# A change to a kernel

A Trainium2 kernel in Tile for eight cores. Each change is traced through the code before it is run; then its result is given, and at the end why.

## The inputs

From the reference program:

~~~python
kernel_name = 'mk_adaln_d1_jaxref_r4_3fd88b'
_drawn_inputs = setup_float32
def setup_float32(seed: int=0):
    np.random.seed(seed)
    _w = jnp.asarray
    def _L0_attn_setup():
        import jax, jax.numpy as jnp
        import numpy as np
        D_MODEL = 256
        NHEAD = 16
        D_K = D_MODEL // NHEAD
        MAX_REL = 256
        key = jax.random.key(0)
        ks = jax.random.split(key, 6)
        B, S = (4, 512)
        s = 1.0 / np.sqrt(D_MODEL)
        x = jax.random.normal(ks[0], (B, S, D_MODEL), dtype=jnp.float32)
        W_qkv = jax.random.normal(ks[1], (D_MODEL, 3 * D_MODEL), dtype=jnp.float32) * s
        b_qkv = jnp.zeros((3 * D_MODEL,), dtype=jnp.float32)
        W_out = jax.random.normal(ks[2], (D_MODEL, D_MODEL), dtype=jnp.float32) * s
        b_out = jnp.zeros((D_MODEL,), dtype=jnp.float32)
        rel_bias = jax.random.normal(ks[3], (2 * MAX_REL + 1, NHEAD), dtype=jnp.float32) * 0.02
        return {'x': x, 'W_qkv': W_qkv, 'b_qkv': b_qkv, 'W_out': W_out, 'b_out': b_out, 'rel_bias': rel_bias}
    _L0_attn_in = _L0_attn_setup()
    def _L0_ffn_setup():
        import jax, jax.numpy as jnp
        import numpy as np
        B, S, H, E, K, I = (4, 512, 256, 8, 2, 1024)
        GATE_EPS = 1e-06
        LN_EPS = 1e-05
        key = jax.random.key(0)
        k0, k1, k2, k3 = jax.random.split(key, 4)
        x = jax.random.normal(k0, (B, S, H), jnp.float32)
        gate_w = jax.random.normal(k1, (E, H), jnp.float32) * np.float32(np.sqrt(2.0 / (H + E)))
        expert_bias = jnp.zeros((E,), jnp.float32)
        w_up = jax.random.normal(k2, (E, I, H), jnp.float32) * np.float32(np.sqrt(2.0 / (H + I)))
        w_down = jax.random.normal(k3, (E, H, I), jnp.float32) * np.float32(np.sqrt(2.0 / (H + I)))
        return {'x': x, 'gate_w': gate_w, 'expert_bias': expert_bias, 'w_up': w_up, 'w_down': w_down}
    _L0_ffn_in = _L0_ffn_setup()
    _L0_c = _w((lambda *s: np.random.randn(*s).astype(np.float32) * 0.05)(8, 256))
    _L0_wmod = _w((lambda *s: np.random.randn(*s).astype(np.float32) * 0.05)(256, 6 * 256) * 256 ** (-0.5))
    _d = {'L0_attn_x': _L0_attn_in['x'], 'L0_attn_W_qkv': _L0_attn_in['W_qkv'], 'L0_attn_b_qkv': _L0_attn_in['b_qkv'], 'L0_attn_W_out': _L0_attn_in['W_out'], 'L0_attn_b_out': _L0_attn_in['b_out'], 'L0_attn_rel_bias': _L0_attn_in['rel_bias'], 'L0_ffn_gate_w': _L0_ffn_in['gate_w'], 'L0_ffn_expert_bias': _L0_ffn_in['expert_bias'], 'L0_ffn_w_up': _L0_ffn_in['w_up'], 'L0_ffn_w_down': _L0_ffn_in['w_down'], 'L0_c': _L0_c, 'L0_wmod': _L0_wmod}
    _x0 = _d['L0_attn_x']
    _d['L0_attn_x'] = jax.random.normal(jax.random.fold_in(jax.random.key(0), 1), (8, 512, 256), dtype=_x0.dtype)
    del _x0
    return _d
def setup_float32(seed=0):
    import zlib
    import numpy as np
    out = dict(_drawn_inputs(seed))
    spreads = {'L0_attn_b_qkv': (0.0, 0.1), 'L0_attn_b_out': (0.0, 0.1), 'L0_ffn_expert_bias': (0.0, 0.1)}
    factors = {'L0_attn_rel_bias': 62.397}
    for name, (base, spread) in spreads.items():
        noise = np.random.default_rng([zlib.crc32(name.encode()), seed]).standard_normal(out[name].shape)
        drawn = base * np.exp(spread * noise) if base else spread * noise
        out[name] = jnp.asarray(drawn.astype(out[name].dtype))
    for name, factor in factors.items():
        out[name] = (out[name] * factor).astype(out[name].dtype)
    return out
def setup_inputs():
    return {k: jnp.asarray(v).astype(jnp.bfloat16) for k, v in setup_float32(0).items()}
~~~

## The kernel

This version passes the check below. Parts that the changes do not touch are left out, as marked.

~~~python
import concourse.bass as bass
import concourse.tile as tile
from concourse import mybir
from concourse.masks import make_identity
from contextlib import ExitStack
BF = mybir.dt.bfloat16
F16 = mybir.dt.float16
F32 = mybir.dt.float32
I32 = mybir.dt.int32
U32 = mybir.dt.uint32
ALU = mybir.AluOpType
ACT = mybir.ActivationFunctionType
AX = mybir.AxisListType
EN = mybir.EngineType
def input_shard_spec():
    m = ("core_a", "core_b", "hbm")
    return {"L0_attn_x": (m, None, None), "L0_c": (m, None)}
def kernel(tc, ins, outs):
    nc = tc.nc
    x_d = ins["L0_attn_x"]
    out = outs[0]
    S, D, H = 512, 256, 16
    V, G, A, P = nc.vector, nc.gpsimd, nc.scalar, nc.tensor
    with (
        tc.sbuf_pool(name="const", bufs=1) as cp,
        tc.sbuf_pool(name="work", bufs=1) as wp,
        tc.tile_pool(name="dram", bufs=1, space=bass.MemoryType.DRAM) as dp,
    ):
# ... lines 29 to 32 left out
        rel_sb = cp.tile([128, 4, H], BF, name="rel_sb")
        x_sb = wp.tile([128, 4, D], BF, name="x_sb")
        cvec = cp.tile([128, 2], BF, name="cvec")
        wmod = cp.tile([128, 2, 1536], BF, name="wmod")
        rel_last = cp.tile([1, H], BF, name="rel_last")
        wqkv = cp.tile([128, 2, 768], BF, name="wqkv")
        bqkv = cp.tile([1, 768], BF, name="bqkv")
# ... lines 40 to 48 left out
        ident = cp.tile([128, 128], BF, name="ident")
        make_identity(nc, ident[:])
        ones = cp.tile([128, 512], BF, name="ones")
        V.memset(ones[:], 1.0)
        wqk = cp.tile([128, 2, 2, H, 32], BF, name="wqk")
        V.memset(wqk[:], 0.0)
        bqk = cp.tile([1, 2, H, 32], BF, name="bqk")
        V.memset(bqk[:], 0.0)
        epst = cp.tile([128, 1], F32, name="epst")
        V.memset(epst[:], 1e-5)
        v_sb = ap.tile([128, 4, H, 17], BF, name="v_sb")
        G.memset(v_sb[:, :, :, 16:17], 1.0)
        tri = cp.tile([128, 128], BF, name="tri")
        G.affine_select(out=tri[:], in_=ones[:, 0:128], pattern=[[1, 128]], compare_op=ALU.is_ge, fill=0.0, base=0, channel_multiplier=-1)
        bout = cp.tile([1, D], BF, name="bout")
        G.dma_start(out=bout[:], in_=ins["L0_attn_b_out"].rearrange("(o n) -> o n", o=1))
        ebias = cp.tile([8, 1], BF, name="ebias")
        G.dma_start(out=ebias[:], in_=ins["L0_ffn_expert_bias"].rearrange("(n o) -> n o", o=1))
        gate_n = cp.tile([8, D], BF, name="gate_n")
        G.dma_start(out=gate_n[:], in_=ins["L0_ffn_gate_w"][:, :])
        wout = cp.tile([128, 2, D], BF, name="wout")
        G.dma_start(out=wout[:], in_=ins["L0_attn_W_out"].rearrange("(t p) n -> p t n", p=128))
        io512 = cp.tile([128, 512], F16, name="io512")
        G.iota(io512[:], pattern=[[1, 512]], base=1, channel_multiplier=0, allow_small_or_imprecise_dtypes=True)
        io8 = cp.tile([128, 8], F32, name="io8")
        G.iota(io8[:], pattern=[[1, 8]], base=0, channel_multiplier=0, allow_small_or_imprecise_dtypes=True)
        identf = cp.tile([8, 8], F32, name="identf")
        onesf = cp.tile([8, 128], F32, name="onesf")
        G.memset(onesf[:], 1.0)
        rec = wp.tile([128, 4, 2, 2], F32, name="rec")
        for k in range(2):
            G.iota(rec[:, :, k, 0:1], pattern=[[128, 4], [1, 1]], base=1, channel_multiplier=1, allow_small_or_imprecise_dtypes=True)
        zrow = cp.tile([128, 16], F32, name="zrow")
        G.memset(zrow[:], 0.0)
        rec_d = [dp.tile([1024, 2], F32, name=f"rec_d{k}") for k in range(8)]
        ext_d = dp.tile([2, H, 1024], BF, name="ext_d")
        ext = cp.tile([H, 2, 1024], BF, name="ext")
        toep = ap.tile([128, H, 896], BF, name="toep")
        modr = cp.tile([128, 4, D], F32, name="modr")
        hT = ap.tile([128, 2, S], BF, name="hT")
        hTr = ap.tile([128, 2, S], BF, name="hTr")
        qk = ap.tile([128, 2, 4, S], BF, name="qk")
        bcol = cp.tile([128, 8], F32, name="bcol")
        xT = ap.tile([128, 2, S], BF, name="xT")
        o_nat = ap.tile([128, 4, D], BF, name="o_nat")
        oT = ap.tile([128, 2, S], BF, name="oT")
        psp = es.enter_context(tc.psum_pool(name="psS", bufs=3))
        psa = es.enter_context(tc.psum_pool(name="psA", bufs=2))
        def big(shape, dt=F32, name="big"):
            return psp.tile(shape, dt, name=name, tag="s")
        def small(shape, dt=F32, name="small"):
            return psa.tile(shape, dt, name=name, tag="a")
        pwm = big([128, 512], name="pwm")
        def warm(n):
            for _ in range(n):
                P.matmul(pwm[:], lhsT=ones[:, 0:128], rhs=ones[:], start=True, stop=True)
        warm(5)
        peA, peB = small([H, 512], name="peA"), small([H, 512], name="peB")
        pev = peA[:].rearrange("h (p t) -> h p t", t=4)
        P.matmul(peB[:, 0:255], lhsT=rel_sb[0:1, 0, :], rhs=ones[0:1, 0:255], start=True, stop=True)
        P.matmul(peB[:, 255:512], lhsT=rel_last[:], rhs=ones[0:1, 0:257], start=True, stop=True)
        for t in range(4):
            P.matmul(pev[:, :, t], lhsT=rel_sb[:, t, :], rhs=ident[:], start=True, stop=True)
        sc = cp.tile([128, 2], F32, name="sc")
        sch = cp.tile([128, 2], BF, name="sch")
        scl = cp.tile([128, 2], BF, name="scl")
        A.activation(ext[:, 0, 0:255], peB[:, 0:255], ACT.Exp)
        A.activation(ext[:, 0, 767:1024], peB[:, 255:512], ACT.Exp)
        A.activation(ext[:, 0, 255:767], peA[:], ACT.Exp)
        nc.sync.dma_start(out=ext_d[0], in_=ext[:, 0, :])
        A.activation(sc[:], cvec[:], ACT.Exp, scale=-1.0)
        def load_toep(h0):
            src = bass.AP(tensor=ext_d.tensor, offset=ext_d[(h0 % 4) // 2, h0:h0 + 1, 0:1].offset, ap=[[1, 128], [1024, 2], [1, 896]])
            nc.sync.dma_start(out=toep[:, h0:h0 + 2, :], in_=src)
        load_toep(0)
        def rstd(mv, name):
            ln = wp.tile([128, 4], F32, name=name + "_ln")
            rs = wp.tile([128, 4], F32, name=name + "_rs")
            A.activation(ln[:], mv[:, :, 1], ACT.Ln, bias=epst[:])
            A.activation(rs[:], ln[:], ACT.Exp, scale=-0.5)
            return rs
        st1 = wp.tile([128, 4, 6], F32, name="st1")
        mv1 = wp.tile([128, 4, 2], F32, name="mv1")
        for t in range(4):
            V.bn_stats(out=st1[:, t, :], in_=x_sb[:, t, :])
        for t in range(4):
            V.bn_aggr(out=mv1[:, t, :], in_=st1[:, t, :])
        rs1 = rstd(mv1, "ln1")
        nmr1 = wp.tile([128, 4], F32, name="nmr1")
        xn = ap.tile([128, 4, D], BF, name="xn")
        V.tensor_copy(ext[:, 1, 0:255], peB[:, 0:255])
        V.tensor_copy(ext[:, 1, 767:1024], peB[:, 255:512])
        V.tensor_copy(ext[:, 1, 255:767], peA[:])
        nc.sync.dma_start(out=ext_d[1], in_=ext[:, 1, :])
        load_toep(2)
        V.scalar_tensor_tensor(out=nmr1[:], in0=mv1[:, :, 0], scalar=-1.0, in1=rs1[:], op0=ALU.mult, op1=ALU.mult)
        for t in range(2):
            V.tensor_scalar(out=xn[:, t, :], in0=x_sb[:, t, :], scalar1=mv1[:, t, 0:1], scalar2=rs1[:, t:t + 1], op0=ALU.subtract, op1=ALU.mult)
        for t in range(2, 4):
            A.activation(xn[:, t, :], x_sb[:, t, :], ACT.Identity, scale=rs1[:, t:t + 1], bias=nmr1[:, t:t + 1])
        V.tensor_scalar(out=sc[:], in0=sc[:], scalar1=1.0, scalar2=None, op0=ALU.add)
        V.reciprocal(sc[:], sc[:])
        V.tensor_tensor(out=sc[:], in0=sc[:], in1=cvec[:], op=ALU.mult)
        V.tensor_copy(sch[:], sc[:])
        V.tensor_tensor(out=scl[:], in0=sc[:], in1=sch[:], op=ALU.subtract)
        modc = cp.tile([128, 2, 2, 2], F32, name="modc")
        def mod_cols(x):
            pc = small([128, 4], name="pc")
            for i in range(4):
                k = 0
                c = 6 * x + i
                for t in range(2):
                    for s_ in (sch, scl):
                        P.matmul(pc[:, i:i + 1], lhsT=wmod[:, t, c * 128:(c + 1) * 128], rhs=s_[:, t:t + 1], start=(k == 0), stop=(k == 3))
                        k += 1
            V.tensor_copy(modc[:, x], pc[:].rearrange("p (y z) -> p y z", y=2))
            V.tensor_scalar(out=modc[:, x, 1, :], in0=modc[:, x, 1, :], scalar1=1.0, scalar2=None, op0=ALU.add)
        warm(5)
        mod_cols(0)
        warm(2)
        V.tensor_copy(wqk[:, :, :, :, 0:16], wqkv[:, :, 0:512].rearrange("p t (s h d) -> p t s h d", s=2, h=H))
        V.tensor_copy(bqk[:, :, :, 0:16], bqkv[:, 0:512].rearrange("p (s h d) -> p s h d", s=2, h=H))
        pT = [big([128, S], BF, name=f"pT{kh}") for kh in range(2)]
        for kh in range(2):
            for t in range(4):
                P.transpose(pT[kh][:, t * 128:(t + 1) * 128], xn[:, t, kh * 128:(kh + 1) * 128], ident[:])
        hTrv = hTr[:].rearrange("p k (t j) -> p k t j", t=4)
        pTr = [p_[:].rearrange("p (t j) -> p t j", t=4)[:, :, ::-1] for p_ in pT]
        for o_, i_ in ((hT[:, 0, :], pT[0][:]), (hTrv[:, 0], pTr[0])):
            V.tensor_scalar(out=o_, in0=i_, scalar1=modc[:, 0, 1, 0:1], scalar2=modc[:, 0, 0, 0:1], op0=ALU.mult, op1=ALU.add)
        for o_, i_ in ((hT[:, 1, :], pT[1][:]), (hTrv[:, 1], pTr[1])):
            A.activation(o_, i_, ACT.Identity, scale=modc[:, 0, 1, 1:2], bias=modc[:, 0, 0, 1:2])
# ... lines 181 to 187 left out
        bvT = cp.tile([128, 2], BF, name="bvT")
        V.tensor_copy(bvT[:], pb[:, 8:10])
        wqkf = wqk[:].rearrange("p t s h d -> p t (s h d)")
        def qk_half(g, s):
            pq = small([128, S], name="pq")
            c0 = (s * 4 + g) * 128
            for kh in range(2):
                P.matmul(pq[:], lhsT=wqkf[:, kh, c0:c0 + 128], rhs=(hT, hTr)[s][:, kh, :], start=(kh == 0), stop=(kh == 1))
            if s == 0:
                V.tensor_scalar(out=qk[:, 0, g, :], in0=pq[:], scalar1=bcol[:, g:g + 1], scalar2=0.25, op0=ALU.add, op1=ALU.mult)
            else:
                V.tensor_scalar(out=qk[:, 1, g, :], in0=pq[:], scalar1=bcol[:, 4 + g:5 + g], scalar2=None, op0=ALU.add)
        def qk_first():
            pq = [big([128, S], name=f"pq{s_}") for s_ in range(2)]
            for s in range(2):
                c0 = s * 512
                for kh in range(2):
                    P.matmul(pq[s][:], lhsT=wqkf[:, kh, c0:c0 + 128], rhs=(hT, hTr)[s][:, kh, :], start=(kh == 0), stop=(kh == 1))
            V.tensor_scalar(out=qk[:, 0, 0, :], in0=pq[0][:], scalar1=bcol[:, 0:1], scalar2=0.25, op0=ALU.add, op1=ALU.mult)
            A.activation(qk[:, 1, 0, :], pq[1][:], ACT.Identity, bias=bcol[:, 4:5])
        def v_all():
            for i in range(2):
                pv = small([128, 2, D], name="pv")
                for a in range(2):
                    t = 2 * i + a
                    for kh in range(2):
                        P.matmul(pv[:, a, :], lhsT=hTr[:, kh, t * 128:(t + 1) * 128], rhs=wqkv[:, kh, 512:768], start=(kh == 0), stop=(kh == 1))
                V.tensor_copy(v_sb[:, 2 * i:2 * i + 2, :, 0:16], pv[:].rearrange("p t (h d) -> p t h d", h=H))
        nc.sync.dma_start(out=wmod[:, :, 512:1536], in_=wm_v[:, :, 512:1536])
        for h0 in range(4, 16, 2):
            load_toep(h0)
        wup = wp.tile([128, 8, 2, 1024], BF, name="wup")
        wdn = wp.tile([128, 8, 8, D], BF, name="wdn")
        for e in range(8):
            nc.sync.dma_start_transpose(out=wup[:, e], in_=ins["L0_ffn_w_up"][e])
            nc.sync.dma_start_transpose(out=wdn[:, e], in_=ins["L0_ffn_w_down"][e])
        scr = cp.tile([128, 2, 2, 128], BF, name="scr")
        sgn = cp.tile([128, 2, D], F32, name="sgn")
        mag = cp.tile([128, 2, D], F32, name="mag")
        woutg = cp.tile([128, 2, D], BF, name="woutg")
        boutg = cp.tile([1, D], BF, name="boutg")
        boutf = cp.tile([1, D], F32, name="boutf")
        gp = cp.tile([8, D], F32, name="gp")
        gs = cp.tile([8, D], F32, name="gs")
        gm = cp.tile([8, 4], F32, name="gm")
        gT = cp.tile([128, 2, 2, 8], BF, name="gT")
        GG = cp.tile([128, 2, 2, 8], BF, name="GG")
        woT = cp.tile([128, 2, D], BF, name="woT")
        boT = cp.tile([128, 2], BF, name="boT")
        bg = cp.tile([1, 2, 8], BF, name="bg")
        cst = cp.tile([128, 8], F32, name="cst")
        cdg = cp.tile([8, 8], F32, name="cdg")
        gcb = cp.tile([128, D], F32, name="gcb")
        gsb = cp.tile([128, D], F32, name="gsb")
        def prep0():
            for t in range(2):
                V.tensor_scalar(out=scr[:, t, 0, :], in0=ones[:, 0:128], scalar1=sch[:, t:t + 1], scalar2=None, op0=ALU.mult)
                V.tensor_scalar(out=scr[:, t, 1, :], in0=ones[:, 0:128], scalar1=scl[:, t:t + 1], scalar2=None, op0=ALU.mult)
        def prep0b(q):
            pr = small([128, 512], name="pr")
            k = 0
            for t in range(2):
                for v in range(2):
                    P.matmul(pr[:], lhsT=scr[:, t, v, :], rhs=wmod[:, t, 512 + q * 512:1024 + q * 512], start=(k == 0), stop=(k == 3))
                    k += 1
            V.tensor_copy(modr[:, 2 * q:2 * q + 2, :].rearrange("p a d -> p (a d)"), pr[:])
        def prep1():
            for i, r in enumerate((0, 3)):
                G.tensor_scalar(out=sgn[:, i, :], in0=modr[:, r, :], scalar1=0.0, scalar2=2.0, op0=ALU.is_ge, op1=ALU.mult)
# ... lines 257 to 260 left out
                if i == 0:
                    for t in range(2):
                        G.tensor_tensor(out=woutg[:, t, :], in0=wout[:, t, :], in1=modr[:, 0, :], op=ALU.mult)
                    G.tensor_tensor(out=boutf[:], in0=bout[:], in1=modr[0:1, 0, :], op=ALU.mult)
                    G.tensor_scalar(out=modr[:, 2, :], in0=modr[:, 2, :], scalar1=1.0, scalar2=None, op0=ALU.add)
                    G.tensor_tensor(out=gp[:], in0=gate_n[:], in1=modr[0:8, 2, :], op=ALU.mult)
                    G.tensor_tensor(out=gs[:], in0=gate_n[:], in1=modr[0:8, 1, :], op=ALU.mult)
            G.tensor_tensor(out=gcb[:], in0=modr[:, 3, :], in1=modr[:, 2, :], op=ALU.mult)
            G.tensor_tensor(out=gsb[:], in0=modr[:, 3, :], in1=modr[:, 1, :], op=ALU.mult)
            for k in range(8):
                G.dma_start(out=rec_d[k].rearrange("(p j) c -> p (j c)", p=128), in_=zrow[:])
        def prep2():
            V.tensor_reduce(out=gm[:, 0:1], in_=gp[:], axis=AX.X, op=ALU.add)
            V.tensor_scalar(out=gm[:, 0:1], in0=gm[:, 0:1], scalar1=1.0 / D, scalar2=None, op0=ALU.mult)
            V.tensor_scalar(out=gp[:], in0=gp[:], scalar1=gm[:, 0:1], scalar2=None, op0=ALU.subtract)
            V.tensor_reduce(out=gm[:, 1:2], in_=gs[:], axis=AX.X, op=ALU.add)
            V.tensor_tensor(out=gm[:, 1:2], in0=gm[:, 1:2], in1=ebias[:], op=ALU.add)
            V.tensor_copy(identf[:], ident[0:8, 0:8])
            V.tensor_scalar(out=cdg[:], in0=identf[:], scalar1=gm[:, 1:2], scalar2=None, op0=ALU.mult)
        def prep2b():
            pg = small([128, 32])
            for t in range(2):
                P.transpose(pg[:, t * 8:t * 8 + 8], gp[:, t * 128:(t + 1) * 128], identf[:])
            P.matmul(pg[:, 16:24], lhsT=onesf[:], rhs=cdg[:], start=True, stop=True)
            pgv = pg[:, 0:16].rearrange("p (t e) -> p t e", t=2)
            V.tensor_copy(gT[:, :, 0, :], pgv)
            V.tensor_tensor(out=gT[:, :, 1, :], in0=pgv, in1=gT[:, :, 0, :], op=ALU.subtract)
            V.tensor_copy(cst[:], pg[:, 16:24])
        def prep3():
            pw = small([128, 2, D], BF)
            for hc in range(2):
                for cc in range(2):
                    P.transpose(pw[:, hc, cc * 128:(cc + 1) * 128], woutg[:, cc, hc * 128:(hc + 1) * 128], ident[:])
            V.tensor_copy(woT[:], pw[:])
        def prep3b():
            pbv = small([1, D], name="pbv")
            for cc in range(2):
                P.matmul(pbv[:], lhsT=bvT[:, cc:cc + 1], rhs=woutg[:, cc, :], start=(cc == 0), stop=(cc == 1))
            V.tensor_tensor(out=boutg[:], in0=boutf[:], in1=pbv[:], op=ALU.add)
        def prep4a():
            pg = small([128, 48])
            for cc in range(2):
                k = 0
                for hc in range(2):
                    for v in range(2):
                        P.matmul(pg[:, cc * 8:cc * 8 + 8], lhsT=woT[:, hc, cc * 128:(cc + 1) * 128], rhs=gT[:, hc, v, :], start=(k == 0), stop=(k == 3))
                        k += 1
            for hc in range(2):
                P.matmul(pg[:, 40 + hc:41 + hc], lhsT=boutg[0:1, hc * 128:(hc + 1) * 128], rhs=ones[0:1, 0:1], start=True, stop=True)
            V.tensor_copy(boT[:], pg[:, 40:42])
            pgv = pg[:, 0:16].rearrange("p (t e) -> p t e", t=2)
            V.tensor_copy(GG[:, :, 0, :], pgv)
            V.tensor_tensor(out=GG[:, :, 1, :], in0=pgv, in1=GG[:, :, 0, :], op=ALU.subtract)
        def prep4b():
            pg = small([1, 8])
            k = 0
            for hc in range(2):
                for v in range(2):
                    P.matmul(pg[:], lhsT=boT[:, hc:hc + 1], rhs=gT[:, hc, v, :], start=(k == 0), stop=(k == 3))
                    k += 1
            V.tensor_copy(bg[:, 0, :], pg[:])
            V.tensor_tensor(out=bg[:, 1, :], in0=pg[:], in1=bg[:, 0, :], op=ALU.subtract)
        def prep5():
            px = small([128, 2, S], BF)
            for kh in range(2):
                for t in range(4):
                    P.transpose(px[:, kh, t * 128:(t + 1) * 128], x_sb[:, t, kh * 128:(kh + 1) * 128], ident[:])
            V.tensor_copy(xT[:], px[:])
        def o_transpose(c):
            po_ = small([128, S], BF)
            for t in range(4):
                P.transpose(po_[:, t * 128:(t + 1) * 128], o_nat[:, t, c * 128:(c + 1) * 128], ident[:])
            V.tensor_copy(oT[:, c, :], po_[:])
        side = {0: [lambda: qk_half(1, 0)], 1: [lambda: qk_half(1, 1), prep0], 2: [lambda: prep0b(0)], 3: [lambda: prep0b(1), prep1],
                4: [lambda: mod_cols(1)], 5: [lambda: qk_half(2, 0)], 6: [lambda: qk_half(2, 1)], 7: [prep2, prep3],
                8: [lambda: qk_half(3, 0)], 9: [lambda: qk_half(3, 1)], 10: [prep2b], 11: [prep5, prep3b], 12: [prep4a], 13: [prep4b],
                14: [lambda: plg_part(0)], 15: [lambda: plg_part(2)]}
        avs = [None] * 4
        def unit(u):
            g, kt, k = u // 8, (u // 2) % 4, u % 2
            return g, kt, (k if u // 2 in (0, 15) else 1 - k)
        def bias_mm(u, sp):
            g, kt, pr_ = unit(u)
            if pr_ == 1:
                for a in range(2):
                    h = 4 * g + 2 + a
                    P.matmul(sp[:, a, :], lhsT=ident[:], rhs=toep[:, h, 384 - 128 * kt:896 - 128 * kt], start=True, stop=False)
        def score_mm(u, sp):
            g, kt, pr_ = unit(u)
            for a in range(2):
                hh = 2 * pr_ + a
                pl_, ph_ = 32 * hh, 32 * hh + 32
                P.matmul(sp[:, a, :], lhsT=qk[pl_:ph_, 1, g, kt * 128:(kt + 1) * 128], rhs=qk[pl_:ph_, 0, g, :], start=(pr_ == 0), stop=True, tile_position=(pl_, 0))
        def scores(us):
            res = []
            for u in us:
                res.append(big([128, 2, S], name="sp"))
                bias_mm(u, res[-1])
            for u, sp in zip(us, res):
                score_mm(u, sp)
            return res
        def softexp(u, sp):
            g, kt, pr_ = unit(u)
            ex = ap.tile([128, 2, S], BF, name="ex", bufs=6)
            if pr_ == 1:
                A.activation(ex[:], sp[:], ACT.Exp)
            else:
                er = ap.tile([128, 2, S], BF, name="er", bufs=3)
                A.activation(er[:], sp[:], ACT.Exp)
                V.tensor_tensor(out=ex[:], in0=er[:], in1=toep[:, 4 * g:4 * g + 2, 384 - 128 * kt:896 - 128 * kt], op=ALU.mult)
            return ex
        def av_step(u, ex):
            g, kt, pr_ = unit(u)
            if u % 8 == 0:
                avs[g] = small([128, 4, 4, 17], name="av")
            av = avs[g]
            for a in range(2):
                hh = 2 * pr_ + a
                for t in range(4):
                    first = u % 8 == 0 and a == 0 and t == 0
                    P.matmul(av[:, t, hh, :], lhsT=ex[:, a, t * 128:(t + 1) * 128], rhs=v_sb[:, kt, 4 * g + hh, :],
                             start=first, stop=(kt == 3), skip_group_check=True)
            if u % 8 == 7:
                rc = ap.tile([128, 4, 4], F32, name="rc", bufs=2)
                V.reciprocal(rc[:], av[:, :, :, 16])
                V.tensor_tensor(out=o_nat[:, :, g * 64:(g + 1) * 64].rearrange("p t (h d) -> p t h d", h=4), in0=av[:, :, :, 0:16],
                                in1=rc[:].rearrange("p t (h o) -> p t h o", o=1).to_broadcast([128, 4, 4, 16]), op=ALU.mult)
                if g == 1:
                    o_transpose(0)
        po = [None, None]
        plg = None
        def plg_part(t0):
            nonlocal plg
            if t0 == 0:
                plg = small([128, 4, 8], name="plg")
            for t in range(t0, t0 + 2):
                for v in range(2):
                    P.matmul(plg[:, t, :], lhsT=ones[0:1, 0:128], rhs=bg[:, v, :], start=(t == 0 and v == 0), stop=False, skip_group_check=True)
                    for kh in range(2):
                        P.matmul(plg[:, t, :], lhsT=xT[:, kh, t * 128:(t + 1) * 128], rhs=gT[:, kh, v, :], start=False, stop=False, skip_group_check=True)
                    P.matmul(plg[:, t, :], lhsT=oT[:, 0, t * 128:(t + 1) * 128], rhs=GG[:, 0, v, :], start=False, stop=False, skip_group_check=True)
        def po_part(i):
            po[i] = big([128, 2, D], name=f"po{i}")
            for a in range(2):
                t = 2 * i + a
                P.matmul(po[i][:, a, :], lhsT=ident[:], rhs=x_sb[:, t, :], start=(a == 0), stop=False, skip_group_check=True)
                P.matmul(po[i][:, a, :], lhsT=ones[0:1, 0:128], rhs=boutg[:], start=False, stop=False, skip_group_check=True)
                P.matmul(po[i][:, a, :], lhsT=oT[:, 0, t * 128:(t + 1) * 128], rhs=woutg[:, 0, :], start=False, stop=False, skip_group_check=True)
        qk_first()
        sps = scores([0])
        v_all()
        sps += scores([1])
        last = None
        for i in range(16):
            nxt = scores([2 * i + 2, 2 * i + 3]) if i < 15 else None
            ex = [softexp(2 * i + k, sps[k]) for k in range(2)]
            if last is not None:
                av_step(2 * i - 1, last)
            for f in side.get(i, []):
                f()
            if i == 15:
                po_part(0)
            av_step(2 * i, ex[0])
            last = ex[1]
            if i == 15:
                po_part(1)
                av_step(31, last)
            sps = nxt
        o_transpose(1)
        for t in range(4):
            P.matmul(po[t // 2][:, t % 2, :], lhsT=oT[:, 1, t * 128:(t + 1) * 128], rhs=woutg[:, 1, :], start=False, stop=True, skip_group_check=True)
        for t in range(4):
            for v in range(2):
                P.matmul(plg[:, t, :], lhsT=oT[:, 1, t * 128:(t + 1) * 128], rhs=GG[:, 1, v, :], start=False, stop=(v == 1), skip_group_check=True)
        st2 = wp.tile([128, 4, 6], F32, name="st2")
        mv2 = wp.tile([128, 4, 2], F32, name="mv2")
        for t in range(4):
            V.bn_stats(out=st2[:, t, :], in_=po[t // 2][:, t % 2, :])
        for t in range(4):
            V.bn_aggr(out=mv2[:, t, :], in_=st2[:, t, :])
        rs2 = rstd(mv2, "ln2")
        nmr = wp.tile([128, 4], F32, name="nmr")
        lg = wp.tile([128, 4, 8], F32, name="lg")
        mx = wp.tile([128, 4, 8], F32, name="mx")
        ix = wp.tile([128, 4, 8], U32, name="ix")
        ixf = wp.tile([128, 4, 2], F32, name="ixf")
        m12 = wp.tile([128, 2, 4, 8], F32, name="m12")
        M = wp.tile([128, 4, 8], BF, name="M")
        zb = wp.tile([128, 4, D], BF, name="zb")
        x1 = wp.tile([128, 4, D], F32, name="x1")
        V.scalar_tensor_tensor(out=nmr[:], in0=mv2[:, :, 0], scalar=-1.0, in1=rs2[:], op0=ALU.mult, op1=ALU.mult)
        for t in range(4):
            A.activation(zb[:, t, :], po[t // 2][:, t % 2, :], ACT.Identity, scale=rs2[:, t:t + 1], bias=nmr[:, t:t + 1])
        el = wp.tile([128, 4, 8], F32, name="el")
        rsb = rs2[:].rearrange("p (t o) -> p t o", o=1).to_broadcast([128, 4, 8])
        V.tensor_tensor(out=lg[:], in0=plg[:], in1=rsb, op=ALU.mult)
        V.tensor_tensor(out=lg[:], in0=lg[:], in1=cst[:].rearrange("p (o e) -> p o e", o=1).to_broadcast([128, 4, 8]), op=ALU.add)
        for t in range(4):
            V.max(out=mx[:, t, :], in_=lg[:, t, :])
        G.tensor_tensor(out=el[:], in0=lg[:], in1=mx[:, :, 0:1].to_broadcast([128, 4, 8]), op=ALU.subtract)
        for t in range(4):
            V.max_index(out=ix[:, t, :], in_max=mx[:, t, :], in_values=lg[:, t, :])
# ... lines 463 to 466 left out
        V.tensor_tensor(out=M[:], in0=m12[:, 0], in1=m12[:, 1], op=ALU.add)
# ... lines 468 to 472 left out
        cnt = wp.tile([128, 8], F32, name="cnt")
        offi = wp.tile([128, 8], F32, name="offi")
        off0 = wp.tile([128, 8], F32, name="off0")
        reg_i = wp.tile([1, 16], I32, name="reg_i")
        rk = wp.tile([128, 4, 8], F32, name="rk")
        V.tensor_scalar(out=reg_i[:, 0:8], in0=prk[0:1, 4, :], scalar1=1.0, scalar2=None, op0=ALU.max)
        V.tensor_tensor(out=rk[:], in0=prk[:, 0:4, :], in1=M[:], op=ALU.mult)
        Pm = [None] * 8
        def build_P(e):
            Pm[e] = mp.tile([128, 4, 512], BF, name="Pm", bufs=2)
            for t in range(4):
                V.tensor_scalar(out=Pm[e][:, t, :], in0=io512[:], scalar1=rk[:, t, e:e + 1], scalar2=None, op0=ALU.is_equal)
        zs = wp.tile([128, 4], F32, name="zs")
        wsum = wp.tile([128, 4], F32, name="wsum")
        pos = wp.tile([128, 4, 8], F32, name="pos")
        pk = wp.tile([128, 2, 4, 8], F32, name="pk")
        pk2 = wp.tile([128, 2, 4, 8], F32, name="pk2")
        posf = wp.tile([128, 2, 4], F32, name="posf")
        posu = wp.tile([128, 2, 4], U32, name="posu")
        A.activation(el[:], el[:], ACT.Exp)
        A.preload_act_table_set("gelu_and_others")
        for i in range(2):
            A.copy(x1[:, 2 * i:2 * i + 2, :], po[i][:])
        es.close()
        mp = es.enter_context(tc.sbuf_pool(name="moe", bufs=1, reuse_waits="tile"))
        build_P(0)
        V.tensor_copy(cnt[:], prk[:, 4, :])
        psh, ash1, ash2 = [], [], []
        def load_counts(e0, e1):
            _, n = nc.values_load_multi_w_load_instructions(reg_i[0:1, e0:e1], engines=[EN.PE, EN.Activation], min_val=1, max_val=512,
                                                            skip_runtime_bounds_check_because="counts over 512 tokens")
            for e in range(e0, e1):
                psh.append(P.shape_register(e))
                P.move_shape([psh[e]], [[(1, n[e - e0])]])
                ash1.append(A.shape_register(2 * e))
                ash2.append(A.shape_register(2 * e + 1))
                A.move_shape([ash1[e], ash2[e]], [[(1, n[e - e0])], [(1, n[e - e0]), (512, 2)]])
        load_counts(0, 1)
        V.tensor_tensor_scan(out=offi[:], data0=cnt[:], data1=cnt[:], initial=0.0, op0=ALU.add, op1=ALU.bypass)
        V.tensor_tensor(out=off0[:], in0=offi[:], in1=cnt[:], op=ALU.subtract)
# ... lines 513 to 515 left out
        V.tensor_tensor(out=pos[:], in0=rk[:], in1=off0[:].rearrange("p (o e) -> p o e", o=1).to_broadcast([128, 4, 8]), op=ALU.add)
# ... lines 517 to 519 left out
        V.tensor_reduce(out=posf[:], in_=pk[:], axis=AX.X, op=ALU.add)
        V.tensor_scalar(out=posu[:], in0=posf[:], scalar1=-1.0, scalar2=None, op0=ALU.add)
        V.tensor_reduce(out=zs[:], in_=el[:], axis=AX.X, op=ALU.add)
        V.tensor_reduce(out=rec[:, :, :, 1].rearrange("p t k -> p k t"), in_=pk2[:], axis=AX.X, op=ALU.add)
        V.tensor_reduce(out=wsum[:], in_=rec[:, :, :, 1], axis=AX.X, op=ALU.add)
        V.scalar_tensor_tensor(out=wsum[:], in0=zs[:], scalar=1e-6, in1=wsum[:], op0=ALU.mult, op1=ALU.add)
        V.reciprocal(wsum[:], wsum[:])
        V.tensor_tensor(out=rec[:, :, :, 1], in0=rec[:, :, :, 1], in1=wsum[:].rearrange("p (t o) -> p t o", o=1).to_broadcast([128, 4, 2]), op=ALU.mult)
        recs = mp.tile([128, 8, 8, 2], F32, name="recs")
# ... lines 529 to 534 left out
        yT = mp.tile([128, 2, 1536], BF, name="yT")
        C = mp.tile([128, 8, 512], BF, name="C")
        recv_ = mp.tile([128, 8, 2], F32, name="recv_")
        base = mp.tile([128, 4, D], F32, name="base")
        zf = mp.tile([128, D], F32, name="zf", bufs=2)
        with tc.psum_pool(name="psu", bufs=2) as psu, tc.psum_pool(name="psx", bufs=1) as psx:
            pyT = [psx.tile([128, 512], F32, name=f"pyT{c}") for c in range(2)]
            for c in range(2):
                V.memset(pyT[c][:], 0.0)
            def gather(e, xg, half):
                for t in range(4):
                    P.matmul(xg[:, half, :].shape_from_register(psh[e]), lhsT=zb[:, t, half * 128:(half + 1) * 128],
                             rhs=Pm[e][:, t, :].shape_from_register(psh[e]), start=(t == 0), stop=(t == 3))
            def xg_out(e, xg):
                xs = mp.tile([128, 2, 512], BF, name="xs", bufs=2)
                for c in range(2):
                    A.activation(xs[:, c, :].shape_from_register(ash1[e]), xg[:, c, :].shape_from_register(ash1[e]), ACT.Identity,
                                 scale=modc[:, 1, 1, c:c + 1], bias=modc[:, 1, 0, c:c + 1])
                return xs
            def down(e, hm, q):
                c, ih = q // 2, q % 2
                for ic in range(4 * ih, 4 * ih + 4):
                    P.matmul(pyT[c][:].shape_from_register(psh[e]), lhsT=wdn[:, e, ic, c * 128:(c + 1) * 128],
                             rhs=hm[:, ic, :].shape_from_register(psh[e]), start=(ic == 0), stop=(ic == 7))
            def y_out(e, c, eng=None):
                if eng is A:
                    A.copy(yT[:, c, bass.ds(oreg[e], 512)], pyT[c][:])
                else:
                    V.tensor_copy(yT[:, c, bass.ds(oreg[e], 512)], pyT[c][:])
            def base_step(t):
                G.tensor_scalar(out=zf[:], in0=x1[:, t, :], scalar1=mv2[:, t, 0:1], scalar2=rs2[:, t:t + 1], op0=ALU.subtract, op1=ALU.mult)
                G.tensor_tensor(out=zf[:], in0=zf[:], in1=gcb[:], op=ALU.mult)
                G.tensor_tensor(out=zf[:], in0=zf[:], in1=gsb[:], op=ALU.add)
                G.tensor_tensor(out=base[:, t, :], in0=zf[:], in1=x1[:, t, :], op=ALU.add)
            xg = psx.tile([128, 2, 512], F32, name="xg")
# ... lines 570 to 574 left out
            for e in range(8):
                hm = mp.tile([128, 8, 512], BF, name="hm", bufs=2)
                xs_next = None
                if e + 1 < 8:
                    xg = psx.tile([128, 2, 512], F32, name="xg")
                for j in range(4):
                    pu = psu.tile([128, 2, 512], F32, name="pu")
# ... lines 582 to 613 left out
        y = mp.tile([128, 8, D], BF, name="y")
        mine = [mp.tile([128, D], BF, name=f"mine{t}") for t in range(4)]
        st3 = wp.tile([128, 4, 6], F32, name="st3")
        mv3 = wp.tile([128, 4, 2], F32, name="mv3")
        ln3 = wp.tile([128, 4], F32, name="ln3")
        rs3 = wp.tile([128, 4], F32, name="rs3")
        with tc.psum_pool(name="pst", bufs=2) as pst, tc.psum_pool(name="psc", bufs=1) as psc:
            for b in range(8):
                pt = pst.tile([128, D], BF, name="pt")
# ... lines 623 to 628 left out
            for t in range(4):
                pa = psc.tile([128, D], F32, name=f"pa{t}")
# ... lines 631 to 636 left out
                tmp = mp.tile([128, D], F32, name="tmp", bufs=2)
# ... lines 638 to 640 left out
        every = [mp.tile([128, 8, D], BF, name=f"every{t}") for t in range(4)]
# ... lines 642 to 650 left out
~~~

## The check

Each version is built for the chip and then run in the instruction-level simulator with its race detector on. The run must end, and the outputs must be finite and agree with the reference within bounds. A version can fail by a data race, a semaphore race, a deadlock, NaN or inf, wrong values, a read of memory that it has not written, or a refusal by the build. The simulator fills memory that was never written with NaN and refuses most reads of bytes that still belong to an earlier tile. Tile gives a tile its slot at its first write; tiles of one tag take their slots in the order in which the code first writes them, while other ready work may be reordered; a deadlock over slots is found when the kernel is built.

## Change 1, to the kernel above

~~~diff
--- before.py
+++ after.py
@@ -98,13 +98,14 @@
             return psp.tile(shape, dt, name=name, tag="s")
         def small(shape, dt=F32, name="small"):
             return psa.tile(shape, dt, name=name, tag="a")
-        pwm = big([128, 512], name="pwm")
+        pwm = small([128, 512], name="pwm")
         def warm(n):
             for _ in range(n):
                 P.matmul(pwm[:], lhsT=ones[:, 0:128], rhs=ones[:], start=True, stop=True)
         warm(5)
-        peA, peB = small([H, 512], name="peA"), small([H, 512], name="peB")
-        pev = peA[:].rearrange("h (p t) -> h p t", t=4)
+        pe_ = big([H, 2, 512], name="pe_")
+        peA, peB = pe_[:, 0, :], pe_[:, 1, :]
+        pev = peA.rearrange("h (p t) -> h p t", t=4)
         P.matmul(peB[:, 0:255], lhsT=rel_sb[0:1, 0, :], rhs=ones[0:1, 0:255], start=True, stop=True)
         P.matmul(peB[:, 255:512], lhsT=rel_last[:], rhs=ones[0:1, 0:257], start=True, stop=True)
         for t in range(4):
@@ -112,15 +113,14 @@
         sc = cp.tile([128, 2], F32, name="sc")
         sch = cp.tile([128, 2], BF, name="sch")
         scl = cp.tile([128, 2], BF, name="scl")
+        A.activation(sc[:], cvec[:], ACT.Exp, scale=-1.0)
         A.activation(ext[:, 0, 0:255], peB[:, 0:255], ACT.Exp)
         A.activation(ext[:, 0, 767:1024], peB[:, 255:512], ACT.Exp)
-        A.activation(ext[:, 0, 255:767], peA[:], ACT.Exp)
+        A.activation(ext[:, 0, 255:767], peA, ACT.Exp)
         nc.sync.dma_start(out=ext_d[0], in_=ext[:, 0, :])
-        A.activation(sc[:], cvec[:], ACT.Exp, scale=-1.0)
         def load_toep(h0):
-            src = bass.AP(tensor=ext_d.tensor, offset=ext_d[(h0 % 4) // 2, h0:h0 + 1, 0:1].offset, ap=[[1, 128], [1024, 2], [1, 896]])
+            src = bass.AP(tensor=ext_d.tensor, offset=ext_d[0 if h0 < 4 else (h0 % 4) // 2, h0:h0 + 1, 0:1].offset, ap=[[1, 128], [1024, 2], [1, 896]])
             nc.sync.dma_start(out=toep[:, h0:h0 + 2, :], in_=src)
-        load_toep(0)
         def rstd(mv, name):
             ln = wp.tile([128, 4], F32, name=name + "_ln")
             rs = wp.tile([128, 4], F32, name=name + "_rs")
@@ -136,21 +136,16 @@
         rs1 = rstd(mv1, "ln1")
         nmr1 = wp.tile([128, 4], F32, name="nmr1")
         xn = ap.tile([128, 4, D], BF, name="xn")
-        V.tensor_copy(ext[:, 1, 0:255], peB[:, 0:255])
-        V.tensor_copy(ext[:, 1, 767:1024], peB[:, 255:512])
-        V.tensor_copy(ext[:, 1, 255:767], peA[:])
-        nc.sync.dma_start(out=ext_d[1], in_=ext[:, 1, :])
-        load_toep(2)
+        V.tensor_scalar(out=sc[:], in0=sc[:], scalar1=1.0, scalar2=None, op0=ALU.add)
+        V.reciprocal(sc[:], sc[:])
+        V.tensor_tensor(out=sc[:], in0=sc[:], in1=cvec[:], op=ALU.mult)
+        V.tensor_copy(sch[:], sc[:])
+        V.tensor_tensor(out=scl[:], in0=sc[:], in1=sch[:], op=ALU.subtract)
         V.scalar_tensor_tensor(out=nmr1[:], in0=mv1[:, :, 0], scalar=-1.0, in1=rs1[:], op0=ALU.mult, op1=ALU.mult)
         for t in range(2):
             V.tensor_scalar(out=xn[:, t, :], in0=x_sb[:, t, :], scalar1=mv1[:, t, 0:1], scalar2=rs1[:, t:t + 1], op0=ALU.subtract, op1=ALU.mult)
         for t in range(2, 4):
             A.activation(xn[:, t, :], x_sb[:, t, :], ACT.Identity, scale=rs1[:, t:t + 1], bias=nmr1[:, t:t + 1])
-        V.tensor_scalar(out=sc[:], in0=sc[:], scalar1=1.0, scalar2=None, op0=ALU.add)
-        V.reciprocal(sc[:], sc[:])
-        V.tensor_tensor(out=sc[:], in0=sc[:], in1=cvec[:], op=ALU.mult)
-        V.tensor_copy(sch[:], sc[:])
-        V.tensor_tensor(out=scl[:], in0=sc[:], in1=sch[:], op=ALU.subtract)
         modc = cp.tile([128, 2, 2, 2], F32, name="modc")
         def mod_cols(x):
             pc = small([128, 4], name="pc")
@@ -166,6 +161,12 @@
         warm(5)
         mod_cols(0)
         warm(2)
+        V.tensor_copy(ext[:, 1, 0:255], peB[:, 0:255])
+        V.tensor_copy(ext[:, 1, 767:1024], peB[:, 255:512])
+        V.tensor_copy(ext[:, 1, 255:767], peA)
+        nc.sync.dma_start(out=ext_d[1], in_=ext[:, 1, :])
+        load_toep(0)
+        load_toep(2)
         V.tensor_copy(wqk[:, :, :, :, 0:16], wqkv[:, :, 0:512].rearrange("p t (s h d) -> p t s h d", s=2, h=H))
         V.tensor_copy(bqk[:, :, :, 0:16], bqkv[:, 0:512].rearrange("p (s h d) -> p s h d", s=2, h=H))
         pT = [big([128, S], BF, name=f"pT{kh}") for kh in range(2)]
@@ -225,7 +226,8 @@
         sgn = cp.tile([128, 2, D], F32, name="sgn")
         mag = cp.tile([128, 2, D], F32, name="mag")
         woutg = cp.tile([128, 2, D], BF, name="woutg")
-        boutg = cp.tile([1, D], BF, name="boutg")
+        boutg = cp.tile([128, D], BF, name="boutg")
+        G.memset(boutg[:], 0.0)
         boutf = cp.tile([1, D], F32, name="boutf")
         gp = cp.tile([8, D], F32, name="gp")
         gs = cp.tile([8, D], F32, name="gs")
@@ -234,7 +236,8 @@
         GG = cp.tile([128, 2, 2, 8], BF, name="GG")
         woT = cp.tile([128, 2, D], BF, name="woT")
         boT = cp.tile([128, 2], BF, name="boT")
-        bg = cp.tile([1, 2, 8], BF, name="bg")
+        bg = cp.tile([128, 2, 8], BF, name="bg")
+        G.memset(bg[:], 0.0)
         cst = cp.tile([128, 8], F32, name="cst")
         cdg = cp.tile([8, 8], F32, name="cdg")
         gcb = cp.tile([128, D], F32, name="gcb")
@@ -271,11 +274,12 @@
                 G.dma_start(out=rec_d[k].rearrange("(p j) c -> p (j c)", p=128), in_=zrow[:])
         def prep2():
             V.tensor_reduce(out=gm[:, 0:1], in_=gp[:], axis=AX.X, op=ALU.add)
+            V.tensor_reduce(out=gm[:, 1:2], in_=gs[:], axis=AX.X, op=ALU.add)
+            V.tensor_copy(identf[:], ident[0:8, 0:8])
             V.tensor_scalar(out=gm[:, 0:1], in0=gm[:, 0:1], scalar1=1.0 / D, scalar2=None, op0=ALU.mult)
+            V.tensor_tensor(out=gm[:, 1:2], in0=gm[:, 1:2], in1=ebias[:], op=ALU.add)
+        def prep2c():
             V.tensor_scalar(out=gp[:], in0=gp[:], scalar1=gm[:, 0:1], scalar2=None, op0=ALU.subtract)
-            V.tensor_reduce(out=gm[:, 1:2], in_=gs[:], axis=AX.X, op=ALU.add)
-            V.tensor_tensor(out=gm[:, 1:2], in0=gm[:, 1:2], in1=ebias[:], op=ALU.add)
-            V.tensor_copy(identf[:], ident[0:8, 0:8])
             V.tensor_scalar(out=cdg[:], in0=identf[:], scalar1=gm[:, 1:2], scalar2=None, op0=ALU.mult)
         def prep2b():
             pg = small([128, 32])
@@ -296,7 +300,7 @@
             pbv = small([1, D], name="pbv")
             for cc in range(2):
                 P.matmul(pbv[:], lhsT=bvT[:, cc:cc + 1], rhs=woutg[:, cc, :], start=(cc == 0), stop=(cc == 1))
-            V.tensor_tensor(out=boutg[:], in0=boutf[:], in1=pbv[:], op=ALU.add)
+            V.tensor_tensor(out=boutg[0:1, :], in0=boutf[:], in1=pbv[:], op=ALU.add)
         def prep4a():
             pg = small([128, 48])
             for cc in range(2):
@@ -318,8 +322,8 @@
                 for v in range(2):
                     P.matmul(pg[:], lhsT=boT[:, hc:hc + 1], rhs=gT[:, hc, v, :], start=(k == 0), stop=(k == 3))
                     k += 1
-            V.tensor_copy(bg[:, 0, :], pg[:])
-            V.tensor_tensor(out=bg[:, 1, :], in0=pg[:], in1=bg[:, 0, :], op=ALU.subtract)
+            V.tensor_copy(bg[0:1, 0, :], pg[:])
+            V.tensor_tensor(out=bg[0:1, 1, :], in0=pg[:], in1=bg[0:1, 0, :], op=ALU.subtract)
         def prep5():
             px = small([128, 2, S], BF)
             for kh in range(2):
@@ -331,17 +335,19 @@
             for t in range(4):
                 P.transpose(po_[:, t * 128:(t + 1) * 128], o_nat[:, t, c * 128:(c + 1) * 128], ident[:])
             V.tensor_copy(oT[:, c, :], po_[:])
-        side = {0: [lambda: qk_half(1, 0)], 1: [lambda: qk_half(1, 1), prep0], 2: [lambda: prep0b(0)], 3: [lambda: prep0b(1), prep1],
-                4: [lambda: mod_cols(1)], 5: [lambda: qk_half(2, 0)], 6: [lambda: qk_half(2, 1)], 7: [prep2, prep3],
-                8: [lambda: qk_half(3, 0)], 9: [lambda: qk_half(3, 1)], 10: [prep2b], 11: [prep5, prep3b], 12: [prep4a], 13: [prep4b],
-                14: [lambda: plg_part(0)], 15: [lambda: plg_part(2)]}
+        side = {0: [lambda: qk_half(1, 0)], 1: [lambda: qk_half(1, 1)], 2: [prep0], 3: [lambda: prep0b(0)], 4: [lambda: prep0b(1), prep1],
+                5: [lambda: qk_half(2, 0)], 6: [lambda: qk_half(2, 1), lambda: mod_cols(1)], 7: [prep5],
+                9: [lambda: qk_half(3, 0)], 10: [lambda: qk_half(3, 1), prep2], 11: [prep2c, prep3], 12: [prep2b, prep3b], 13: [prep4a], 14: [prep4b],
+                15: [lambda: plg_part(0), lambda: plg_part(2)]}
         avs = [None] * 4
         def unit(u):
             g, kt, k = u // 8, (u // 2) % 4, u % 2
             return g, kt, (k if u // 2 in (0, 15) else 1 - k)
+        def plain(u):
+            return u >= 8 and unit(u)[2] == 1
         def bias_mm(u, sp):
             g, kt, pr_ = unit(u)
-            if pr_ == 1:
+            if plain(u):
                 for a in range(2):
                     h = 4 * g + 2 + a
                     P.matmul(sp[:, a, :], lhsT=ident[:], rhs=toep[:, h, 384 - 128 * kt:896 - 128 * kt], start=True, stop=False)
@@ -350,7 +356,7 @@
             for a in range(2):
                 hh = 2 * pr_ + a
                 pl_, ph_ = 32 * hh, 32 * hh + 32
-                P.matmul(sp[:, a, :], lhsT=qk[pl_:ph_, 1, g, kt * 128:(kt + 1) * 128], rhs=qk[pl_:ph_, 0, g, :], start=(pr_ == 0), stop=True, tile_position=(pl_, 0))
+                P.matmul(sp[:, a, :], lhsT=qk[pl_:ph_, 1, g, kt * 128:(kt + 1) * 128], rhs=qk[pl_:ph_, 0, g, :], start=not plain(u), stop=True, tile_position=(pl_, 0))
         def scores(us):
             res = []
             for u in us:
@@ -362,12 +368,12 @@
         def softexp(u, sp):
             g, kt, pr_ = unit(u)
             ex = ap.tile([128, 2, S], BF, name="ex", bufs=6)
-            if pr_ == 1:
+            if plain(u):
                 A.activation(ex[:], sp[:], ACT.Exp)
             else:
                 er = ap.tile([128, 2, S], BF, name="er", bufs=3)
                 A.activation(er[:], sp[:], ACT.Exp)
-                V.tensor_tensor(out=ex[:], in0=er[:], in1=toep[:, 4 * g:4 * g + 2, 384 - 128 * kt:896 - 128 * kt], op=ALU.mult)
+                V.tensor_tensor(out=ex[:], in0=er[:], in1=toep[:, 4 * g + 2 * pr_:4 * g + 2 * pr_ + 2, 384 - 128 * kt:896 - 128 * kt], op=ALU.mult)
             return ex
         def av_step(u, ex):
             g, kt, pr_ = unit(u)
@@ -387,7 +393,7 @@
                                 in1=rc[:].rearrange("p t (h o) -> p t h o", o=1).to_broadcast([128, 4, 4, 16]), op=ALU.mult)
                 if g == 1:
                     o_transpose(0)
-        po = [None, None]
+        po = None
         plg = None
         def plg_part(t0):
             nonlocal plg
@@ -395,17 +401,17 @@
                 plg = small([128, 4, 8], name="plg")
             for t in range(t0, t0 + 2):
                 for v in range(2):
-                    P.matmul(plg[:, t, :], lhsT=ones[0:1, 0:128], rhs=bg[:, v, :], start=(t == 0 and v == 0), stop=False, skip_group_check=True)
+                    P.matmul(plg[:, t, :], lhsT=ones[:, 0:128], rhs=bg[:, v, :], start=(t == 0 and v == 0), stop=False, skip_group_check=True)
                     for kh in range(2):
                         P.matmul(plg[:, t, :], lhsT=xT[:, kh, t * 128:(t + 1) * 128], rhs=gT[:, kh, v, :], start=False, stop=False, skip_group_check=True)
                     P.matmul(plg[:, t, :], lhsT=oT[:, 0, t * 128:(t + 1) * 128], rhs=GG[:, 0, v, :], start=False, stop=False, skip_group_check=True)
-        def po_part(i):
-            po[i] = big([128, 2, D], name=f"po{i}")
-            for a in range(2):
-                t = 2 * i + a
-                P.matmul(po[i][:, a, :], lhsT=ident[:], rhs=x_sb[:, t, :], start=(a == 0), stop=False, skip_group_check=True)
-                P.matmul(po[i][:, a, :], lhsT=ones[0:1, 0:128], rhs=boutg[:], start=False, stop=False, skip_group_check=True)
-                P.matmul(po[i][:, a, :], lhsT=oT[:, 0, t * 128:(t + 1) * 128], rhs=woutg[:, 0, :], start=False, stop=False, skip_group_check=True)
+        def po_part():
+            nonlocal po
+            po = big([128, 4, D], name="po")
+            for t in range(4):
+                P.matmul(po[:, t, :], lhsT=ident[:], rhs=x_sb[:, t, :], start=(t % 2 == 0), stop=False, skip_group_check=True)
+                P.matmul(po[:, t, :], lhsT=ones[:, 0:128], rhs=boutg[:], start=False, stop=False, skip_group_check=True)
+                P.matmul(po[:, t, :], lhsT=oT[:, 0, t * 128:(t + 1) * 128], rhs=woutg[:, 0, :], start=False, stop=False, skip_group_check=True)
         qk_first()
         sps = scores([0])
         v_all()
@@ -419,23 +425,22 @@
             for f in side.get(i, []):
                 f()
             if i == 15:
-                po_part(0)
+                po_part()
             av_step(2 * i, ex[0])
             last = ex[1]
             if i == 15:
-                po_part(1)
                 av_step(31, last)
             sps = nxt
         o_transpose(1)
         for t in range(4):
-            P.matmul(po[t // 2][:, t % 2, :], lhsT=oT[:, 1, t * 128:(t + 1) * 128], rhs=woutg[:, 1, :], start=False, stop=True, skip_group_check=True)
+            P.matmul(po[:, t, :], lhsT=oT[:, 1, t * 128:(t + 1) * 128], rhs=woutg[:, 1, :], start=False, stop=True, skip_group_check=True)
         for t in range(4):
             for v in range(2):
                 P.matmul(plg[:, t, :], lhsT=oT[:, 1, t * 128:(t + 1) * 128], rhs=GG[:, 1, v, :], start=False, stop=(v == 1), skip_group_check=True)
         st2 = wp.tile([128, 4, 6], F32, name="st2")
         mv2 = wp.tile([128, 4, 2], F32, name="mv2")
         for t in range(4):
-            V.bn_stats(out=st2[:, t, :], in_=po[t // 2][:, t % 2, :])
+            V.bn_stats(out=st2[:, t, :], in_=po[:, t, :])
         for t in range(4):
             V.bn_aggr(out=mv2[:, t, :], in_=st2[:, t, :])
         rs2 = rstd(mv2, "ln2")
@@ -450,7 +455,7 @@
         x1 = wp.tile([128, 4, D], F32, name="x1")
         V.scalar_tensor_tensor(out=nmr[:], in0=mv2[:, :, 0], scalar=-1.0, in1=rs2[:], op0=ALU.mult, op1=ALU.mult)
         for t in range(4):
-            A.activation(zb[:, t, :], po[t // 2][:, t % 2, :], ACT.Identity, scale=rs2[:, t:t + 1], bias=nmr[:, t:t + 1])
+            A.activation(zb[:, t, :], po[:, t, :], ACT.Identity, scale=rs2[:, t:t + 1], bias=nmr[:, t:t + 1])
         el = wp.tile([128, 4, 8], F32, name="el")
         rsb = rs2[:].rearrange("p (t o) -> p t o", o=1).to_broadcast([128, 4, 8])
         V.tensor_tensor(out=lg[:], in0=plg[:], in1=rsb, op=ALU.mult)
@@ -492,7 +497,7 @@
         A.activation(el[:], el[:], ACT.Exp)
         A.preload_act_table_set("gelu_and_others")
         for i in range(2):
-            A.copy(x1[:, 2 * i:2 * i + 2, :], po[i][:])
+            A.copy(x1[:, 2 * i:2 * i + 2, :], po[:, 2 * i:2 * i + 2, :])
         es.close()
         mp = es.enter_context(tc.sbuf_pool(name="moe", bufs=1, reuse_waits="tile"))
         build_P(0)
~~~

### Trace

**Step 1. The hunks in order.**
- `pwm` moves from `big` (psS, tag "s", 3 slots) to `small` (psA, tag "a", 2 slots). `peA`/`peB` become halves of one `big([H, 2, 512])`.
- The `sc` Exp moves before the `ext` Exps. `load_toep` selects plane 0 for `h0 < 4`, and `load_toep(0)` moves down.
- The `sc`/`sch`/`scl` chain moves up. The copies into `ext[:, 1]`, their store and `load_toep(0)`, `load_toep(2)` move below `warm(2)`.
- `boutg` and `bg` become 128 rows, zeroed by G, with row 0 written by V.
- `prep2` is split into `prep2` and `prep2c`, and `side` is rescheduled.
- `plain(u)` replaces `pr_ == 1`, and the `toep` slice gains `2 * pr_`.
- `po` becomes one `[128, 4, D]` tile. The ones matmuls use K=128.

**Step 2. PSUM sizes.** Tag "s" is sized by its largest tile, `[128, 2, 512]` F32 = 4096 B, two banks; 3 slots make 6 banks. `pe_` is 2 × 2048 B and `po` is 4 × 256 × 4 = 4096 B, so neither enlarges it. Tag "a": `pwm` is 2048 B, one bank; 2 slots make 2 banks. The total is 8 banks, which fits.

**Step 3. Does `pwm` starve tag "a"?** `pwm` takes one slot and `pc` in `mod_cols(0)` takes the other, freed by the V copy from `pc`. The last printed use of `pwm` is `warm(2)`. The next small tile, `pb`, lies in left-out lines and can take `pc`'s slot. `pq`, `pv` and `av` come later, when `pwm` can be released. Whether left-out lines call `warm` again is not visible. No printed line produces a cycle.

**Step 4. Tag "s" at the start.** `pe_`, `pT0` and `pT1` fill the three slots. `qk_first` then needs two more. `pe_` is last read by `V.tensor_copy(ext[:, 1, 255:767], peA)`, and the `pT` tiles by the `hT`/`hTr` evacuations. None of these reads needs `pq`, so the slots come free.

**Step 5. Contents of `pe_`.** `peB` fills bank 1, columns 0..254 and 255..511. The four strided `pev` matmuls fill bank 0. Each start clears only accumulate bits, and the Trainium skill's PSUM page says data stays; nothing accumulates across these columns. All 512 columns of both halves are written before the Exps. A and V both read these banks, and Tile orders same-bank accesses of two engines. `peA` is already an AP, and its `rearrange` and slices are valid.

**Step 6. Is `sc` ready and unspoiled?** `cvec` feeds the Exp, then V adds 1, takes the reciprocal and multiplies by `cvec`; `sch` and `scl` follow, all before `mod_cols(0)`. The order of values is unchanged.

**Step 7. DRAM planes.** `ext_d[0]` holds exp values from the A writes, and `ext_d[1]` raw values from the V writes.

| h0 | plane |
|---|---|
| 0, 2 | 0 |
| 4, 8, 12 | 0 |
| 6, 10, 14 | 1 |

For h0=2 the read begins at element 2048 of plane 0 and reaches 127 + 1024 + 895 = 2046 further, so 4094; this lies inside heads 2 and 3. Its producer is `nc.sync.dma_start(out=ext_d[0], ...)`. The queue alone would not order the DMAs, but Tile's dependency does; the access uses `ext_d.tensor`, so it names the same DRAM tile.

**Step 8. Do consumers match the planes?** u=0 gives g=0, kt=0, pr 0: no bias matmul, start=True, multiply by `toep[:, 0:2]`. u=1 gives pr 1: `plain` is false, multiply by `toep[:, 2:4]`, now exp values. u=2 gives pr 1 and u=3 pr 0, with the same treatment. u=8 gives g=1, pr 1: plain, bias matmul on heads 6,7 from plane 1, score start=False. u=9 gives pr 0: `toep[:, 4:6]`, exp. u=31 gives pr 1: plain, heads 14,15 raw. Every head agrees with its plane. exp(s)·exp(b) equals exp(s+b), with bf16 rounding in `ext`, `er` and `ex` only.

**Step 9. Could a score accumulate onto old PSUM?** In g=0 both pairs use `start=not plain(u)` = True and overwrite. For plain units `bias_mm` writes all 512 columns of each bank with start=True first. The two heads' row tiles write separate banks, because `sp[:, a, :]` is 2048 B.

**Step 10. `er` and `ex` slots.** g=0 now makes two `er` per trip. The fourth `er` waits for the first multiply, which needs `toep`, `er` and an `ex` slot. With six `ex` slots, at most three or so are live before `av_step` releases them. No cycle.

**Step 11. Side schedule.** Units 8,9 are scored at i=3, after `qk_half(1, *)` at 0 and 1. Units 16,17 come at i=7, after halves at 5 and 6. Units 24,25 come at i=11, after halves at 9 and 10. `prep0` 2, `prep0b` 3 and 4, `prep1` 4 after both (partly left out). `mod_cols(1)` runs at 6. `prep2` 10 gives `gm` and `identf`; `prep2c` 11 gives `gp` and `cdg`; `prep2b` 12 reads them. `prep3` 11 gives `woT`; `prep3b` 12 gives `boutg`; `prep4a` 13 reads both plus `gT`; `prep4b` 14 gives `bg`; `plg_part` 15 reads it. `xT` is from 7, and `oT[:, 0]` from `av_step(15)` at i=8. Every producer is traced before its reader.

**Step 12. Small slots in the loop.** `av` for g=1 opens at i=4 after the side work, and g=0 closes at i=4 through `av_step(7)` before it. The same holds at 8 and 12. One slot thus remains for the short-lived tiles. At i=15, `plg` and `av3` hold both slots; `av_step(31)` frees `av3` before `o_transpose(1)` needs one. Nothing small lies between.

**Step 13. K=128 ones matmuls.** `G.memset(boutg[:], 0.0)` and `G.memset(bg[:], 0.0)` write rows 0..127, and V then writes row 0 only, ordered by the overlap. `ones` is 1.0 everywhere, so the product adds row 0 alone and no unwritten bytes. `[1, D]` already reserved those bytes on every partition, so space does not grow. `prep4a` still reads `boutg[0:1, ...]` with K=1.

**Step 14. `po` accumulation.** t=0 and 1 lie in bank 0, t=2 and 3 in bank 1. `start=(t % 2 == 0)` clears bank 0 at t=0 and bank 1 at t=2. At t=1 and t=3 the first matmul finds clear bits and overwrites. No second start hits an open bank. The tile takes the third "s" slot beside the sps of units 30 and 31. All printed readers use `po[:, t, :]` or `po[:, 2 * i:2 * i + 2, :]`, which matches `x1`'s shape, and `nonlocal po` has its binding.

**Step 15. Weighing.** No printed line gives a fault. The riskiest new access is the g=0 multiply by `toep[:, 2:4]`, closed by `ext_d[0 if h0 < 4 else (h0 % 4) // 2, ...]`. A smaller doubt is `pwm` in the two-slot tag if an unseen line warms again. The forecast is a pass.

Verdict before the run: it passes the check (chance of passing: 88 in 100).

### Result

The version passed the check.

## Why change 1 passed

A near version deadlocked:

~~~text
concourse.bass_interp.DeadlockException: Deadlock detected!
Tile pc_238 (needed by I-239, InstMatmult from kernel.py::156) is waiting for a slot of tag 'a' of pool 'psA' (bufs=2); all of that tag's slots are held by peA_190, peB_191.
If the tiles on a line above must be live at the same time, raise bufs= for their tag or give some of them another tag.
Core 0, ins I-240, InstMatmult from kernel.py::156 deadlocked waiting for instruction I-239, InstMatmult from kernel.py::156 to start in instruction I-240
Core 0, ins I-241, InstMatmult from kernel.py::156 deadlocked waiting for instruction I-240, InstMatmult from kernel.py::156 to start in instruction I-241
[cut]
~~~

From that version to this one:

~~~diff
--- before.py
+++ after.py
@@ -99,11 +99,12 @@
         def small(shape, dt=F32, name="small"):
             return psa.tile(shape, dt, name=name, tag="a")
-        pwm = big([128, 512], name="pwm")
+        pwm = small([128, 512], name="pwm")
         def warm(n):
             for _ in range(n):
                 P.matmul(pwm[:], lhsT=ones[:, 0:128], rhs=ones[:], start=True, stop=True)
         warm(5)
-        peA, peB = small([H, 512], name="peA"), small([H, 512], name="peB")
-        pev = peA[:].rearrange("h (p t) -> h p t", t=4)
+        pe_ = big([H, 2, 512], name="pe_")
+        peA, peB = pe_[:, 0, :], pe_[:, 1, :]
+        pev = peA.rearrange("h (p t) -> h p t", t=4)
         P.matmul(peB[:, 0:255], lhsT=rel_sb[0:1, 0, :], rhs=ones[0:1, 0:255], start=True, stop=True)
         P.matmul(peB[:, 255:512], lhsT=rel_last[:], rhs=ones[0:1, 0:257], start=True, stop=True)
@@ -116,5 +117,5 @@
         A.activation(ext[:, 0, 0:255], peB[:, 0:255], ACT.Exp)
         A.activation(ext[:, 0, 767:1024], peB[:, 255:512], ACT.Exp)
-        A.activation(ext[:, 0, 255:767], peA[:], ACT.Exp)
+        A.activation(ext[:, 0, 255:767], peA, ACT.Exp)
         nc.sync.dma_start(out=ext_d[0], in_=ext[:, 0, :])
         def load_toep(h0):
@@ -163,5 +164,5 @@
         V.tensor_copy(ext[:, 1, 0:255], peB[:, 0:255])
         V.tensor_copy(ext[:, 1, 767:1024], peB[:, 255:512])
-        V.tensor_copy(ext[:, 1, 255:767], peA[:])
+        V.tensor_copy(ext[:, 1, 255:767], peA)
         nc.sync.dma_start(out=ext_d[1], in_=ext[:, 1, :])
         load_toep(0)
~~~

The place most easily broken is `mod_cols(0)`. Its `pc = small([128, 4], name="pc")` needs a slot of tag "a", which has two. The change moved the last reads of the rel-bias PSUM data, `V.tensor_copy(ext[:, 1, 255:767], peA)` and the two `peB` copies, below `mod_cols(0)` and `warm(2)`.

In the near version `peA` and `peB` were two `small` tiles, so they held both slots until those later copies. The message says this: `pc_238`, needed by I-239, waits for tag 'a' of 'psA' (bufs=2), held by `peA_190, peB_191`. Tiles of a tag are first written in code order, so `pc` comes after `peA` and `peB`; and since the kernel's `tc.manual_schedule` (in left-out lines) keeps the V instructions in the written order, the freeing reads stay behind the V copy from `pc`.

This version puts both halves in `pe_ = big([H, 2, 512], name="pe_")` and `pwm` in `small`. During `mod_cols(0)` tag "a" holds `pwm` and `pc`: two tiles, two slots. Tag "s" holds `pe_`, later `pT0` and `pT1`: three tiles, three slots. The last reads of `pe_` precede the `pT` allocation, so `qk_first` can take its slot.

In the starting kernel `peA` and `peB` were also `small`, but their copies stood before `mod_cols(0)`. The deciding rule is that under `tc.manual_schedule` V keeps its written order, so a read that frees a slot cannot run ahead of an earlier V instruction that waits for a tile needing that slot; the message shows the tag and its holders.

On a chip. No chip run of this version is shown, and a pass in the simulator leaves that open.

The trace in hindsight. The forecast was right. Step 3 decided it by counting `pwm` and `pc` into the two slots, with step 4 placing the last read of `pe_` before `qk_first`. Step 15 named the `toep[:, 2:4]` multiply as riskiest; the near run shows the slots of tag "a" were the tighter place, and the trace, whose step 1 noted that the copies move below `warm(2)`, never drew out that they therefore also follow `mod_cols(0)`. Step 3 rested on left-out lines for `pb` and any further `warm`, and step 11 partly on `prep1`. The pass settles the `pwm` doubt for the build and the simulator.

To carry over. When the last read of a PSUM tile moves below another allocation, count the live tiles of that tag at the allocation against its `bufs`, both in the tag the tile leaves and in the one it joins.
